# A change to a kernel

A Trainium2 kernel in raw Bass. Each change is traced through the code before it is run; then its result is given, and at the end why.

## The inputs

From the reference program:

~~~python
kernel_name = 'mk_conv_seq_d2_conv_nchw512_r4_e050a8'
~~~

The reference program's inputs, by name, type and shape:

~~~text
x: float32 [2, 128, 32, 32]
L0_conv_bn1_g: float32 [128]
L0_conv_bn1_b: float32 [128]
L0_conv_bn2_g: float32 [128]
L0_conv_bn2_b: float32 [128]
L0_conv_qw: float32 [8, 16, 16]
L0_conv_kw: float32 [8, 16, 16]
L0_conv_vw: float32 [8, 16, 16]
L0_conv_out_w: float32 [128, 128]
L0_conv_out_b: float32 [128]
L0_conv_off_dw_w: float32 [16, 1, 6, 6]
L0_conv_off_dw_b: float32 [16]
L0_conv_off_pw_w: float32 [2, 16]
L0_conv_cpb_w1: float32 [2, 32]
L0_conv_cpb_b1: float32 [32]
L0_conv_cpb_w2: float32 [32, 32]
L0_conv_cpb_b2: float32 [32]
L0_conv_cpb_w3: float32 [32, 1]
L0_conv_cpb_b3: float32 [1]
L0_conv_mlp_w1: float32 [512, 128]
L0_conv_mlp_b1: float32 [512]
L0_conv_mlp_w2: float32 [128, 512]
L0_conv_mlp_b2: float32 [128]
L1_conv_bn1_g: float32 [128]
L1_conv_bn1_b: float32 [128]
L1_conv_bn2_g: float32 [128]
L1_conv_bn2_b: float32 [128]
L1_conv_qw: float32 [8, 16, 16]
L1_conv_kw: float32 [8, 16, 16]
L1_conv_vw: float32 [8, 16, 16]
L1_conv_out_w: float32 [128, 128]
L1_conv_out_b: float32 [128]
L1_conv_off_dw_w: float32 [16, 1, 6, 6]
L1_conv_off_dw_b: float32 [16]
L1_conv_off_pw_w: float32 [2, 16]
L1_conv_cpb_w1: float32 [2, 32]
L1_conv_cpb_b1: float32 [32]
L1_conv_cpb_w2: float32 [32, 32]
L1_conv_cpb_b2: float32 [32]
L1_conv_cpb_w3: float32 [32, 1]
L1_conv_cpb_b3: float32 [1]
L1_conv_mlp_w1: float32 [512, 128]
L1_conv_mlp_b1: float32 [512]
L1_conv_mlp_w2: float32 [128, 512]
L1_conv_mlp_b2: float32 [128]
~~~

## The kernel

This version passes the check below. Parts that the changes do not touch are left out, as marked.

~~~python
from contextlib import ExitStack
import numpy as np
import concourse.bass as bass
from concourse import mybir
F32 = mybir.dt.float32
F32R = mybir.dt.float32r
BF16 = mybir.dt.bfloat16
ALU = mybir.AluOpType
ACT = mybir.ActivationFunctionType
AX_X = mybir.AxisListType.X
LAYERS, B, C, H, W = 2, 2, 128, 32, 32
G, DH = 8, 16
HW = H * W
KS, DF = 6, 4
HD = WD = 8
NKV = HD * WD
HID = 32
FF = 4 * C
OFF_SCALE = 4.0
EPS = 1e-05
PAD = H + 2
SEGS = LAYERS * B
PAIRS = G // 2
UNITS = SEGS * PAIRS
ROWS = CT = 4
STRIDES = 8
PHASES = 2 * UNITS
UNIT_STEPS = 2 * STRIDES
SEG_STEPS = PAIRS * UNIT_STEPS
ALL_STEPS = SEGS * SEG_STEPS
HALF = HW // 2
CHUNKS = HW // 128
MLP_PARTS = FF // 128
UPS = MLP_PARTS // 2
H1_BUFS = 3
H2_BUFS = 2
RING = 3
PRODUCTS = ((0, 0), (0, 1), (0, 2), (1, 0), (1, 1), (2, 0))
FY_ROWS = len(PRODUCTS) * CT
BIAS_ROWS = (FY_ROWS, FY_ROWS + 1, FY_ROWS + 2)
VEC = ["bn1_g", "bn1_b", "bn2_g", "bn2_b", "out_b", "mlp_b2", "dw_b", "w1x", "w1y", "b1", "b3"]
COLS, _at = {}, 0
for _name, _n in ([(v, 1) for v in VEC] + [("mlp_b1", 4), ("dw_w", KS * KS), ("pw", 2 * 2 * PAIRS), ("qw", 128)]
                  + [("kw", 128), ("vw", 128), ("out_w", 128), ("w2", 128), ("b2_row", 128), ("w3", STRIDES * 32),
                     ("mlp_w1", FF), ("mlp_w2", FF)]):
    COLS[_name] = (_at, _at + _n)
    _at += _n
WCOLS = _at
MLP_AT = COLS["mlp_w1"][0]
EARLY = COLS["qw"][1]
CONST, _at = {}, 0
for _name, _n in [("ident", 128), ("gridq", W), ("gridkv", 2), ("neg_x", 1), ("neg_y", CHUNKS), ("ones", 32), ("own", 2),
                  ("part", 3), ("is_bias", 1), ("own_key", 128)]:
    CONST[_name] = (_at, _at + _n)
    _at += _n
CCOLS = _at
BEFORE_SLOTS = {
    ("dve", "norm1", 0): 28, ("pe", "q", 0): 28, ("act", "q_out", 0): 28, ("pool", "conv_products", 0): 31,
    ("pool", "conv_products", 1): 31, ("dve", "conv_products", 0): 31, ("dve", "conv_products", 1): 32,
    ("pe", "image_t", 0): 30, ("act", "image_t_out", 0): 30, ("dve", "conv_sum", 0): 33,
    ("dve", "conv_sum", 1): 34, ("act", "conv_gelu", 0): 33, ("pe", "offset", 0): 35,
    ("act", "offset_tanh", 0): 35, ("dve", "positions", 0): 38, ("pe", "spread", 0): 37,
    ("act", "features", 0): 37, ("act", "spread_out", 0): 38, ("dve", "features_sign", 0): 40,
    ("act", "distances", 0): 39, ("act", "distances", 1): 40, ("act", "distances", 2): 41,
    ("act", "distances", 3): 42, ("dve", "hats", 0): 43, ("dve", "hats", 1): 45,
    ("pool", "hat_products", 0): 43, ("pool", "hat_products", 1): 45, ("dve", "hat_products", 0): 46,
    ("dve", "hat_products", 1): 47, ("pe", "sample", 0): 48, ("dve", "sample_out", 0): 50,
    ("pe", "keys_values", 0): 51, ("act", "keys_values_out", 0): 51,
}
AFTER_SLOTS = {
    ("pe", "attend", 0): 5, ("act", "attend_out", 0): 5, ("dve", "reciprocal", 0): 9, ("dve", "divide", 0): 12,
    ("pe", "project", 0): 12, ("dve", "residual1", 0): 14, ("pe", "mlp_up", 0): 14, ("act", "mlp_gelu", 0): 14,
    ("pe", "mlp_up", 1): 15, ("act", "mlp_gelu", 1): 15, ("pe", "mlp_down", 0): 17, ("dve", "residual2", 0): 19,
}
SOFTMAX_SLOTS = {("pe", "scores_t"): 2, ("dve", "score_max"): 4, ("act", "widen_max"): 3,
                 ("pe", "max_off"): 4, ("act", "exp"): 4}
TERMS_SLOT = 12
PROLOGUE = {
    "pe": ["q", "image_t", "offset", "spread", "u_rows"],
    "act": ["q_out", "image_t_out", "conv_gelu", "offset_tanh", "features", "spread_out"] + ["distances"] * 4,
    "dve": ["norm1", "w1y_rows", "conv_products", "conv_products", "conv_sum", "conv_sum", "positions", "features_sign",
            "fy_weights", "hidden_terms"],
    "pool": ["conv_products", "conv_products", "hat_products", "hat_products"],
}
LATE_SLOTS = {("dve", "hats", 0): 1, ("dve", "hats", 1): 1, ("dve", "hat_products", 0): 2, ("dve", "hat_products", 1): 2,
              ("pe", "sample", 0): 3, ("dve", "sample_out", 0): 4, ("pe", "keys_values", 0): 5,
              ("act", "keys_values_out", 0): 5}
QK_STRIDE = 6
def plan():
    at = {e: {} for e in ("pe", "act", "dve", "pool")}
    parts = {}
    for (engine, stage, part) in list(BEFORE_SLOTS) + list(AFTER_SLOTS):
        parts[engine, stage] = max(parts.get((engine, stage), 0), part + 1)
    def put(engine, step, stage, n):
        at[engine].setdefault(step, []).append((stage, n))
    for engine, stages in PROLOGUE.items():
        for k, stage in enumerate(stages):
            put(engine, -1, stage, stages[:k].count(stage))
    for (engine, stage, n), step in LATE_SLOTS.items():
        put(engine, step, stage, n)
    put("pe", 20, "u_rows", 1)
    put("dve", 21, "fy_weights", 1)
    for half in range(2 * SEGS):
        end = SEG_STEPS * (half // 2 + 1) - STRIDES * (1 - half % 2)
        for (engine, stage, part), step in AFTER_SLOTS.items():
            put(engine, end + step, stage, parts[engine, stage] * half + part)
    for phase in range(PHASES):
        for (engine, stage), step in SOFTMAX_SLOTS.items():
            put(engine, STRIDES * (phase + 1) + step, stage, phase)
    for unit in range(1, UNITS):
        put("dve", UNIT_STEPS * (unit - 1) + TERMS_SLOT, "hidden_terms", unit)
    for seg in range(1, SEGS):
        for (engine, stage, part), step in BEFORE_SLOTS.items():
            put(engine, SEG_STEPS * (seg - 1) + step, stage, parts[engine, stage] * seg + part)
    return at
PLAN = plan()
LAST_STEP = max(max(at) for at in PLAN.values())
RELEASES = {"spread": 2, "keys_values": 5, "attend": 2, "mlp_up": 2}
RING_STAGES = ("u_rows", "q", "image_t", "offset", "spread", "sample", "keys_values", "scores_t", "attend",
               "project", "mlp_up", "mlp_down")
def ring():
    order = [(s, n) for s, n in PLAN["pe"][-1] if s in RING_STAGES]
    for step in range(LAST_STEP + 1):
        if step < ALL_STEPS:
            order += [("z", 2 * step), ("z", 2 * step + 1)]
        order += [(s, n) for s, n in PLAN["pe"].get(step, []) if s in RING_STAGES]
    place, filled, emptied = {}, [0] * RING, [0] * RING
    for k, (stage, n) in enumerate(order):
        pair = k % RING
        before = emptied[pair]
        filled[pair] += 1
        emptied[pair] += RELEASES.get(stage, 1)
        place[stage, n] = (pair, filled[pair], before, emptied[pair])
    return place
PLACE = ring()
def build(nc, x_in, consts, weights, x_out, features_dram, fy_dram, reciprocals_dram):
    with ExitStack() as ctx:
        def sb(name, shape, dt=F32):
            return ctx.enter_context(nc.sbuf_tensor(name, shape, dt))
        def ps(name, n):
            return ctx.enter_context(nc.psum_tensor(name, [128, n], F32))
        def sem(name):
            return ctx.enter_context(nc.semaphore(name))
        const = sb("const", [128, CCOLS])
        wts = [sb(f"wts{l}", [128, WCOLS]) for l in range(LAYERS)]
        x = [sb(f"x{b}", [128, HW]) for b in range(B)]
        scale = sb("scale", [128, LAYERS, 2])
        work = sb("work", [128, HW])
        xn = xn2 = attended = work
        qpad = [sb(f"qpad{p}", [128, PAD, PAD]) for p in range(2)]
        image_t = sb("image_t", [128, CHUNKS, C])
        conv_prod = sb("conv_prod", [128, NKV, KS * KS])
        conv = sb("conv", [128, NKV])
        conv_act = sb("conv_act", [128, NKV])
        tanh = sb("tanh", [128, 2, PAIRS])
        coord = sb("coord", [128, 4, 2 * PAIRS])
        pos = sb("pos", [128, 2 * PAIRS, W])
        pos_log = pos_abs = sb("pos_abs", [128, 2 * PAIRS, W])
        feat = pos_sign = sb("pos_sign", [128, 2 * PAIRS, W])
        fy_part = [sb(f"fy_part{s}", [128, PAIRS, W], BF16) for s in range(3)]
        fy_rest = sb("fy_rest", [128, PAIRS, W])
        hat_x = sb("hat_x", [128, 512])
        big = sb("big", [128, MLP_PARTS * HW])
        mlp_h = big[:].rearrange("p (c n) -> p c n", n=HW)
        hat_y = big[:].rearrange("p (k n) -> p k n", k=CHUNKS)
        bilinear = hat_y
        att_sum = sb("att_sum", [128, HW])
        att_den = sb("att_den", [128, HW])
        packed_sums = sb("packed_sums", [128, G * HALF // 128])
        key_y = work[:, 0:512]
        sampled = sb("sampled", [128, 2, NKV])
        keys_t = [sb(f"keys_t{p}", [128, PAIRS, 128]) for p in range(2)]
        values = [sb(f"values{p}", [128, C]) for p in range(2)]
        hx = [sb(f"hx{p}", [128, CT, STRIDES, W]) for p in range(2)]
        hy = [sb(f"hy{p}", [128, CT, STRIDES, H]) for p in range(2)]
        fy = [sb(f"fy{p}", [128, STRIDES, H], BF16) for p in range(2)]
        h1 = [sb(f"h1_{k}", [128, CT, HALF]) for k in range(H1_BUFS)]
        h2 = [[sb(f"h2_{j}{k}", [128, ROWS // 2, HALF]) for k in range(H2_BUFS)] for j in range(2)]
        w1y_of_key = sb("w1y_of_key", [128, 128])
        u_full = sb("u_full", [128, 128])
        u_rest = sb("u_rest", [128, 128])
        u_part = [sb(f"u_part{s}", [128, 128], BF16) for s in range(3)]
        u_rows = [sb(f"u_rows{l}", [128, 128], BF16) for l in range(LAYERS)]
        neg_max = [sb(f"neg_max{k}", [128, CHUNKS]) for k in range(2)]
        neg_max_wide = sb("neg_max_wide", [128, CHUNKS, NKV], F32R)
        ident_r = sb("ident_r", [128, 128], F32R)
        probs = sb("probs", [128, PAIRS, HW])
        pairs = [ps(f"pair{k}", HW) for k in range(RING)]
        scores = [ps(f"scores{k}", HALF) for k in range(2)]
        const_loaded = sem("const_loaded")
        x_loaded = [sem(f"x_loaded{b}") for b in range(B)]
        early_loaded = [sem(f"early_loaded{l}") for l in range(LAYERS)]
        late_loaded = [sem(f"late_loaded{l}") for l in range(LAYERS)]
        setup_done = sem("setup_done")
        borders_zeroed = sem("borders_zeroed")
        ones_set = sem("ones_set")
        xn_ready = sem("xn_ready")
        conv_multiplied = [sem(f"conv_multiplied{k}") for k in range(2)]
        conv_ready = sem("conv_ready")
        gelu_ready = sem("gelu_ready")
        pos_ready = sem("pos_ready")
        logs_ready = sem("logs_ready")
        feat_ready = sem("feat_ready")
        feat_stored = sem("feat_stored")
        fy_ready = sem("fy_ready")
        fy_stored = sem("fy_stored")
        hats_ready = sem("hats_ready")
        hat_x_ready = sem("hat_x_ready")
        bilinear_ready = [sem(f"bilinear_ready{k}") for k in range(2)]
        distances_ready = sem("distances_ready")
        feat_loaded = [sem(f"feat_loaded{p}") for p in range(2)]
        fy_loaded = [sem(f"fy_loaded{p}") for p in range(2)]
        terms_ready = sem("terms_ready")
        w1y_ready = sem("w1y_ready")
        u_ready = sem("u_ready")
        pair_filled = [sem(f"pair_filled{k}") for k in range(RING)]
        pair_emptied = [sem(f"pair_emptied{k}") for k in range(RING)]
        h1_ready = sem("h1_ready")
        h1_used = sem("h1_used")
        bias_added = sem("bias_added")
        qk_added = sem("qk_added")
        scores_copied = sem("scores_copied")
        max_widened = sem("max_widened")
        max_taken_off = sem("max_taken_off")
        exp_ready = sem("exp_ready")
        sums_packed = sem("sums_packed")
        reciprocal_ready = sem("reciprocal_ready")
        reciprocals_stored = sem("reciprocals_stored")
        reciprocals_spread = sem("reciprocals_spread")
        attended_ready = sem("attended_ready")
        x1_ready = sem("x1_ready")
        xn2_ready = sem("xn2_ready")
        out_stored = sem("out_stored")
        dve_order = sem("dve_order")
        act_order = sem("act_order")
        def w(l, name):
            a, b = COLS[name]
            return wts[l][:, a:b]
        def cst(name):
            a, b = CONST[name]
            return const[:, a:b]
        def bank(h):
            return slice(HALF * h, HALF * (h + 1))
        def pair_of(stage, n):
            return pairs[PLACE[stage, n][0]]
        def wait_filled(engine, stage, n):
            pair, filled, _, _ = PLACE[stage, n]
            engine.wait_ge(pair_filled[pair], filled)
        def wait_emptied(engine, stage, n):
            pair, _, _, emptied = PLACE[stage, n]
            engine.wait_ge(pair_emptied[pair], emptied)
        def conv_product(engine, seg, oy):
            q = qpad[seg % 2][:]
            taps = w(seg // B, "dw_w").rearrange("p (a k) -> p a k", a=1).broadcast_to([128, WD, KS * KS])\
                .rearrange("p o (a b) -> p o a b", a=KS)
            window = bass.AP(tensor=q.tensor, offset=q.offset + DF * oy * PAD,
                             ap=[q.ap[0], [DF, WD], [PAD, KS], [1, KS]])
            out = conv_prod[:, WD * oy:WD * (oy + 1)].rearrange("p o (a b) -> p o a b", a=KS)
            return engine.tensor_tensor(out, window, taps, ALU.mult)
        block = ctx.enter_context(nc.Block())
        @block.sync
        def _(sp):
            def invert_sums(half):
                pair, _, _, emptied = PLACE["attend", half]
                sp.wait_ge(pair_emptied[pair], emptied - 1)
                n = packed_sums[:].shape[1]
                den = att_den[:, bank(half % 2)]
                src = bass.AP(tensor=den.tensor, offset=den.offset, ap=[[DH * den.ap[0][0], G], [n, HALF // n], [1, n]])
                sp.dma_start(packed_sums[:], src).then_inc(sums_packed, 16)
                sp.wait_ge(reciprocal_ready, half + 1)
                r = reciprocals_dram[half]
                sp.dma_start(bass.AP(tensor=r.tensor, offset=r.offset, ap=[[n, 128], [1, n]]), packed_sums[:])\
                    .then_inc(reciprocals_stored, 16)
                sp.wait_ge(reciprocals_stored, 16 * (half + 1))
                src = bass.AP(tensor=r.tensor, offset=r.offset, ap=[[HALF, G], [0, DH], [1, HALF]])
                sp.dma_start(den, src).then_inc(reciprocals_spread, 16)
            def store_features(seg):
                sp.wait_ge(feat_ready, seg + 1)
                sp.dma_start(features_dram[seg].rearrange("c u k q -> k (c u) q"), feat[:]).then_inc(feat_stored, 16)
            def store_fy(seg):
                sp.wait_ge(fy_ready, 3 * (seg + 1))
                for s in range(3):
                    sp.dma_start(fy_dram[seg, s].rearrange("u k q -> k u q"), fy_part[s][:]).then_inc(fy_stored, 16)
            def load_features(unit):
                seg, pair, p = unit // PAIRS, unit % PAIRS, unit % 2
                sp.wait_ge(feat_stored, 16 * (seg + 1))
                if unit >= 2:
                    sp.wait_ge(h1_ready, UNIT_STEPS * (unit - 1))
                for xy, dst in ((0, hx[p]), (1, hy[p])):
                    f = features_dram[seg, xy, pair]
                    for r in range(ROWS):
                        src = bass.AP(tensor=f.tensor, offset=f.offset + CT * STRIDES * r * W,
                                      ap=[[0, HID], [1, CT * STRIDES * W]])
                        sp.dma_start(dst[HID * r:HID * (r + 1)].rearrange("p c t q -> p (c t q)"), src)\
                            .then_inc(feat_loaded[p], 16)
            def load_fy(unit):
                seg, pair, p = unit // PAIRS, unit % PAIRS, unit % 2
                sp.wait_ge(fy_stored, 16 * 3 * (seg + 1))
                if unit < 2:
                    sp.wait_ge(ones_set, p + 1)
                else:
                    wait_filled(sp, "z", 2 * UNIT_STEPS * (unit - 1) - 1)
                for s in range(3):
                    d, at = fy_dram[seg, s, pair], [k for k, (part, _) in enumerate(PRODUCTS) if part == s]
                    for r in range(ROWS):
                        rows = slice(32 * r + CT * at[0], 32 * r + CT * (at[-1] + 1))
# ... lines 307 to 309 left out
            def store_out(half):
                b, h = half // 2 % B, half % 2
                wait_emptied(sp, "mlp_down", half)
                sp.dma_start(x_out[b][:, bank(h)], x[b][:, bank(h)]).then_inc(out_stored, 16)
# ... lines 314 to 320 left out
            for unit in range(UNITS):
                seg, pair = unit // PAIRS, unit % PAIRS
                if pair == 0:
                    store_features(seg)
                    load_features(unit)
                    store_fy(seg)
                else:
                    load_features(unit)
                load_fy(unit)
                if pair < 2 and seg:
                    invert_sums(2 * (seg - 1) + pair)
            store_out(2 * (SEGS - B))
            store_out(2 * (SEGS - B) + 1)
# ... lines 334 to 339 left out
        def _(pool):
            def conv_products(n):
                seg, part = n // 2, n % 2
                wait_emptied(pool, "q", seg)
                if seg:
                    pool.wait_ge(conv_ready, 2 * seg)
                for oy in (2 * part, 2 * part + 1):
                    conv_product(pool, seg, oy).then_inc(conv_multiplied[0], 1)
            def hat_products(n):
                seg, part = n // 2, n % 2
                pool.wait_ge(hats_ready, 2 * seg + 1)
                for k in (2 * part, 2 * part + 1):
                    pool.tensor_tensor(bilinear[:, k], hat_y[:, k], hat_x[:], ALU.mult).then_inc(bilinear_ready[0], 1)
            stages = {"conv_products": conv_products, "hat_products": hat_products}
            for p in range(2):
                pool.memset(qpad[p][:], 0.0).then_inc(borders_zeroed, 1)
# ... lines 356 to 358 left out
            pool.wait_ge(early_loaded[1], 16)
            for g in range(-1, LAST_STEP + 1):
                for name, n in PLAN["pool"].get(g, []):
                    stages[name](n)
        @block.scalar
        def _(act):
            def relu2(g, j):
                wait_filled(act, "z", 2 * g + j)
                if g >= H2_BUFS:
                    act.wait_ge(bias_added, g - H2_BUFS + 1 + j)
                emptied("z", 2 * g + j, act.activation(h2[j][g % H2_BUFS][:].rearrange("p r n -> p (r n)"),
                                                       pair_of("z", 2 * g + j)[:], ACT.Relu))
            def copy_scores(phase):
                unit, h = phase // 2, phase % 2
                seg = unit // PAIRS
                act.wait_ge(bias_added, STRIDES * (phase + 1) + 1)
                act.wait_ge(qk_added, phase + 1)
                if seg:
                    wait_filled(act, "attend", 2 * (seg - 1) + h)
                act.activation(probs[:, unit % PAIRS, bank(h)], scores[phase % 2][:], ACT.Identity, bias=w(seg // B, "b3"))\
                    .then_inc(scores_copied, 1)
            def ordered(ins):
                ordered.n += 1
                ins.then_inc(act_order, 1)
                act.wait_ge(act_order, ordered.n)
            ordered.n = 0
            def emptied(stage, n, ins):
                ins.then_inc(pair_emptied[PLACE[stage, n][0]], 1)
            def q_out(seg):
                if seg < 2:
                    act.wait_ge(borders_zeroed, 2)
                wait_filled(act, "q", seg)
                inner = qpad[seg % 2][:, 1:H + 1, 1:W + 1]
                emptied("q", seg, act.activation(inner, pair_of("q", seg)[:].rearrange("p (y x) -> p y x", y=H), ACT.Copy))
            def image_t_out(seg):
                wait_filled(act, "image_t", seg)
                emptied("image_t", seg, act.activation(image_t[:].rearrange("p k c -> p (k c)"), pair_of("image_t", seg)[:],
                                                       ACT.Copy))
            def conv_gelu(seg):
                act.wait_ge(conv_ready, 2 * (seg + 1))
                act.activation(conv_act[:], conv[:], ACT.Gelu, bias=w(seg // B, "dw_b")).then_inc(gelu_ready, 1)
            def offset_tanh(seg):
                wait_filled(act, "offset", seg)
                emptied("offset", seg, act.activation(tanh[:].rearrange("p c u -> p (c u)"),
                                                      pair_of("offset", seg)[:, 0:2 * PAIRS], ACT.Tanh))
            def features(seg):
                act.wait_ge(pos_ready, seg + 1)
                ordered(act.activation(pos_abs[:], pos[:], ACT.Abs))
                if seg:
                    act.wait_ge(feat_stored, 16 * seg)
                    act.wait_ge(fy_ready, 3 * seg)
                act.activation(pos_sign[:], pos[:], ACT.Sign).then_inc(logs_ready, 1)
                act.activation(pos_log[:], pos_abs[:], ACT.Ln, bias=1.0).then_inc(logs_ready, 1)
            def spread_out(seg):
                wait_filled(act, "spread", seg)
                here = pair_of("spread", seg)
                emptied("spread", seg, act.activation(hat_x[:], here[:, bank(0)], ACT.Abs, bias=cst("neg_x")))
                emptied("spread", seg, act.activation(key_y, here[:, bank(1)], ACT.Copy))
            def distances(n):
                wait_emptied(act, "spread", n // 4)
                for k in (2 * (n % 4), 2 * (n % 4) + 1):
                    act.activation(hat_y[:, k], key_y, ACT.Abs, bias=cst("neg_y")[:, k:k + 1]).then_inc(distances_ready, 1)
            def attend_out(half):
                wait_filled(act, "attend", half)
                here, h = pair_of("attend", half), half % 2
                emptied("attend", half, act.activation(att_den[:, bank(h)], here[:, bank(0)], ACT.Copy))
                emptied("attend", half, act.activation(att_sum[:, bank(h)], here[:, bank(1)], ACT.Copy))
            def keys_values_out(seg):
                wait_filled(act, "keys_values", seg)
                here = pair_of("keys_values", seg)
                for u in range(PAIRS):
                    rows = slice(32 * u, 32 * (u + 1))
                    emptied("keys_values", seg, act.activation(keys_t[seg % 2][rows, u], here[rows, 0:128], ACT.Copy,
                                                               scale=DH ** -0.5))
                emptied("keys_values", seg, act.activation(values[seg % 2][:], here[:, HALF:HALF + C], ACT.Copy))
            def widen_max(phase):
                wait_emptied(act, "scores_t", phase)
                if phase:
                    act.wait_ge(max_taken_off, phase)
                act.activation(neg_max_wide[:], neg_max[phase % 2][:].unsqueeze(2).broadcast_to([128, CHUNKS, NKV]), ACT.Copy)\
                    .then_inc(max_widened, 1)
            def exp(phase):
                unit, h = phase // 2, phase % 2
                act.wait_ge(max_taken_off, phase + 1)
                act.activation(probs[:, unit % PAIRS, bank(h)], scores[phase % 2][:], ACT.Exp, bias=w(unit // PAIRS // B, "b3"))\
                    .then_inc(exp_ready, 1)
            def mlp_gelu(n):
                half, part = n // UPS, n % UPS
                wait_filled(act, "mlp_up", n)
                for k in range(2):
                    c = 2 * part + k
                    emptied("mlp_up", n, act.activation(mlp_h[:, c, bank(half % 2)], pair_of("mlp_up", n)[:, bank(k)], ACT.Gelu,
                                                        bias=w(half // 2 // B, "mlp_b1")[:, c:c + 1]))
            stages = {"q_out": q_out, "image_t_out": image_t_out, "conv_gelu": conv_gelu,
                      "offset_tanh": offset_tanh, "features": features, "spread_out": spread_out,
                      "distances": distances, "attend_out": attend_out,
                      "keys_values_out": keys_values_out, "exp": exp, "widen_max": widen_max,
# ... lines 456 to 459 left out
            act.wait_ge(early_loaded[0], 16)
            for name, n in PLAN["act"][-1]:
                stages[name](n)
            for g in range(LAST_STEP + 1):
                if g == SEG_STEPS // 2:
                    act.wait_ge(early_loaded[1], 16)
                if 1 <= g <= ALL_STEPS:
                    relu2(g - 1, 1)
                if g < ALL_STEPS:
                    relu2(g, 0)
                if g > STRIDES and g % STRIDES == 1 and g <= ALL_STEPS + 1:
                    copy_scores(g // STRIDES - 1)
                for name, n in PLAN["act"].get(g, []):
                    stages[name](n)
        @block.vector
        def _(dve):
            def ordered(ins):
                ordered.n += 1
                ins.then_inc(dve_order, 1)
                dve.wait_ge(dve_order, ordered.n)
            ordered.n = 0
            def emptied(stage, n, ins):
                ins.then_inc(pair_emptied[PLACE[stage, n][0]], 1)
            def first_layer(g):
                unit, h, t = g // UNIT_STEPS, g // STRIDES % 2, g % STRIDES
                if g >= H1_BUFS:
                    dve.wait_ge(h1_used, g - H1_BUFS + 1)
                if g % UNIT_STEPS == 0:
                    dve.wait_ge(terms_ready, 2 * (unit + 1))
                ys = slice(H // 2 * h, H // 2 * (h + 1))
                dve.tensor_tensor(h1[g % H1_BUFS][:].rearrange("p c (y x) -> p c y x", x=W),
                                  hx[unit % 2][:, :, t].unsqueeze(2).broadcast_to([128, CT, H // 2, W]),
                                  hy[unit % 2][:, :, t, ys].unsqueeze(3).broadcast_to([128, CT, H // 2, W]), ALU.max)\
                    .then_inc(h1_ready, 1)
            def norm1(seg):
                l, b = seg // B, seg % B
                if seg < B:
                    dve.wait_ge(x_loaded[b], 16)
                else:
                    for h in range(2):
                        wait_emptied(dve, "mlp_down", 2 * (seg - B) + h)
                if seg:
                    dve.wait_ge(distances_ready, CHUNKS * seg)
                dve.tensor_scalar(xn[:], x[b][:], scale[:, l, 0:1], w(l, "bn1_b"), ALU.mult, ALU.add)\
                    .then_inc(xn_ready, 1)
            def conv_products(n):
                seg, part = n // 2, n % 2
                wait_emptied(dve, "q", seg)
                for oy in (HD // 2 + 2 * part, HD // 2 + 2 * part + 1):
                    conv_product(dve, seg, oy).then_inc(conv_multiplied[1], 1)
            def conv_sum(n):
                seg, part = n // 2, n % 2
                dve.wait_ge(conv_multiplied[part], HD // 2 * (seg + 1))
                if seg >= 1:
                    dve.wait_ge(gelu_ready, seg)
                s = slice(NKV // 2 * part, NKV // 2 * (part + 1))
                dve.tensor_reduce(conv[:, s], conv_prod[:, s], AX_X, ALU.add).then_inc(conv_ready, 1)
            def positions(seg):
# ... lines 518 to 524 left out
                ordered(dve.tensor_scalar(coord[:, 1], coord[:, 0], 2.0, 1.0 / (HD - 1), ALU.mult, ALU.mult))
                ordered(dve.tensor_scalar(coord[:, 2], coord[:, 1], -1.0, None, ALU.add))
                ordered(dve.tensor_scalar(coord[:, 1], coord[:, 2], 1.0, W / 2.0, ALU.add, ALU.mult))
                ordered(dve.tensor_scalar(coord[:, 3], coord[:, 1], -0.5, None, ALU.add))
                dve.tensor_tensor(pos[:], cst("gridq").unsqueeze(1).broadcast_to([128, 2 * PAIRS, W]),
                                  coord[:, 2].unsqueeze(2).broadcast_to([128, 2 * PAIRS, W]), ALU.subtract)\
                    .then_inc(pos_ready, 1)
            def features_sign(seg):
                dve.wait_ge(logs_ready, 2 * (seg + 1))
                dve.tensor_tensor(feat[:], pos_sign[:], pos_log[:], ALU.mult).then_inc(feat_ready, 1)
# ... lines 535 to 544 left out
            def w1y_rows(l):
                dve.wait_ge(late_loaded[l], 16)
                if l:
                    wait_filled(dve, "u_rows", l - 1)
                dve.tensor_scalar(w1y_of_key[:], cst("own_key"), w(l, "w1y"), None, ALU.mult).then_inc(w1y_ready, 1)
            def fy_weights(l):
                wait_filled(dve, "u_rows", l)
# ... lines 552 to 558 left out
                ordered(dve.tensor_tensor(u_part[2][:], u_rest[:], u_part[1][:], ALU.subtract))
                ordered(dve.tensor_scalar(u_full[:], u_part[0][:], cst("part")[:, 0:1], None, ALU.mult))
                ordered(dve.scalar_tensor_tensor(out=u_rest[:], in0=u_part[1][:], scalar=cst("part")[:, 1:2], in1=u_full[:],
                                                 op0=ALU.mult, op1=ALU.add))
# ... lines 563 to 566 left out
            def hats(n):
                dve.wait_ge(distances_ready, CHUNKS // 2 * (n + 1))
                if n % 2 == 0:
                    dve.tensor_scalar(hat_x[:], hat_x[:], 1.0, 1.0, ALU.min, ALU.subtract).then_inc(hat_x_ready, 1)
                    dve.wait_ge(hat_x_ready, n // 2 + 1)
                y = hat_y[:, 4 * (n % 2):4 * (n % 2) + 4]
                dve.tensor_scalar(y, y, 1.0, 1.0, ALU.min, ALU.subtract).then_inc(hats_ready, 1)
            def hat_products(n):
                seg, part = n // 2, n % 2
                dve.wait_ge(hats_ready, 2 * seg + 2)
                for k in (CHUNKS // 2 + 2 * part, CHUNKS // 2 + 2 * part + 1):
                    dve.tensor_tensor(bilinear[:, k], hat_y[:, k], hat_x[:], ALU.mult).then_inc(bilinear_ready[1], 1)
            def sample_out(seg):
                wait_filled(dve, "sample", seg)
                if seg >= 1:
                    wait_filled(dve, "keys_values", seg - 1)
                emptied("sample", seg, dve.tensor_tensor(
                    sampled[:], pair_of("sample", seg)[:, 0:128].rearrange("p (h k) -> p h k", h=2),
                    cst("own").unsqueeze(2).broadcast_to([128, 2, NKV]), ALU.mult))
            def hidden_terms(unit):
                l, p = unit // PAIRS // B, unit % 2
                dve.wait_ge(feat_loaded[p], 16 * 2 * ROWS * (unit // 2 + 1))
                dve.tensor_scalar(hx[p][:], hx[p][:], w(l, "w1x"), w(l, "b1"), ALU.mult, ALU.add).then_inc(terms_ready, 1)
                dve.tensor_scalar(hy[p][:], hy[p][:], w(l, "w1y"), -1.0, ALU.mult, ALU.mult).then_inc(terms_ready, 1)
            def score_max(phase):
                wait_filled(dve, "scores_t", phase)
                if phase >= 2:
                    dve.wait_ge(max_widened, phase - 1)
                emptied("scores_t", phase, dve.tensor_reduce(
                    neg_max[phase % 2][:], pair_of("scores_t", phase)[:, 0:HALF].rearrange("p (n j) -> p n j", j=NKV), AX_X,
                    ALU.max, negate=True))
            def reciprocal(half):
                dve.wait_ge(sums_packed, 16 * (half + 1))
                dve.reciprocal(packed_sums[:], packed_sums[:]).then_inc(reciprocal_ready, 1)
            def divide(half):
                here = bank(half % 2)
                dve.wait_ge(reciprocals_spread, 16 * (half + 1))
                wait_emptied(dve, "attend", half)
                if half // 2 + 1 < SEGS:
                    dve.wait_ge(distances_ready, CHUNKS * (half // 2 + 2))
                dve.tensor_tensor(attended[:, here], att_sum[:, here], att_den[:, here], ALU.mult).then_inc(attended_ready, 1)
            def residual1(half):
                l, b, here = half // 2 // B, half // 2 % B, bank(half % 2)
                wait_filled(dve, "project", half)
                emptied("project", half, dve.scalar_tensor_tensor(
                    out=x[b][:, here], in0=pair_of("project", half)[:, 0:HALF], scalar=w(l, "out_b"), in1=x[b][:, here],
                    op0=ALU.add, op1=ALU.add))
                wait_emptied(dve, "project", half)
                dve.tensor_scalar(xn2[:, here], x[b][:, here], scale[:, l, 1:2], w(l, "bn2_b"), ALU.mult, ALU.add)\
                    .then_inc(xn2_ready, 1)
            def residual2(half):
                l, b, here = half // 2 // B, half // 2 % B, bank(half % 2)
                wait_filled(dve, "mlp_down", half)
                emptied("mlp_down", half, dve.scalar_tensor_tensor(
                    out=x[b][:, here], in0=pair_of("mlp_down", half)[:, 0:HALF], scalar=w(l, "mlp_b2"), in1=x[b][:, here],
                    op0=ALU.add, op1=ALU.add))
            def set_up(l):
                dve.wait_ge(early_loaded[l], 16)
                for k, name in ((0, "bn1_g"), (1, "bn2_g")):
                    ordered(dve.tensor_scalar(scale[:, l, k:k + 1], w(l, name), float(1.0 / np.sqrt(1.0 + EPS)), None,
                                              ALU.mult))
            stages = {"norm1": norm1, "conv_sum": conv_sum, "positions": positions, "fy_weights": fy_weights,
                      "features_sign": features_sign, "hats": hats, "w1y_rows": w1y_rows, "conv_products": conv_products,
                      "hat_products": hat_products, "sample_out": sample_out, "hidden_terms": hidden_terms,
                      "score_max": score_max, "divide": divide, "reciprocal": reciprocal,
# ... lines 632 to 636 left out
            set_up(0)
            for name, n in PLAN["dve"][-1]:
                stages[name](n)
            set_up(1)
            for g in range(LAST_STEP + 1):
                if g < ALL_STEPS:
                    first_layer(g)
                for name, n in PLAN["dve"].get(g, []):
                    stages[name](n)
        @block.tensor
        def _(pe):
            def key_rows(r):
                return slice(32 * r, 32 * (r + 1))
            def z_of(g, r):
                return pair_of("z", 2 * g + r // 2)[:, bank(r % 2)]
            def correction(g, r, **flags):
                unit, h, t = g // UNIT_STEPS, g // STRIDES % 2, g % STRIDES
                y = fy[unit % 2][key_rows(r), t, H // 2 * h:H // 2 * (h + 1)]
                return pe.matmul(z_of(g, r), u_rows[unit // PAIRS // B][key_rows(r)],
                                 y.unsqueeze(2).broadcast_to([32, H // 2, W]), **flags)
            def corrections(g):
                if g:
                    correction(g - 1, 2, start=False, stop=True)
                    filled("z", 2 * (g - 1) + 1, correction(g - 1, 3, start=False, stop=True))
                if g < ALL_STEPS:
                    unit = g // UNIT_STEPS
                    if g % UNIT_STEPS == 0:
                        pe.wait_ge(fy_loaded[unit % 2], 16 * 3 * ROWS * (unit // 2 + 1))
                        pe.wait_ge(u_ready, unit // PAIRS // B + 1)
                    turn("z", 2 * g)
                    correction(g, 0, start=True, stop=False)
                    correction(g, 1, start=True, stop=False)
            def layer2(g):
                l = g // UNIT_STEPS // PAIRS // B
                turn("z", 2 * g + 1)
                pe.wait_ge(h1_ready, g + 1)
                for r in range(ROWS):
                    for c in range(CT):
                        ins = pe.matmul(z_of(g, r)[32 * c:32 * (c + 1)], w(l, "w2")[key_rows(r), key_rows(r)],
                                        h1[g % H1_BUFS][key_rows(r), c], start=r >= 2, stop=r < 2)
                    if r == 1:
                        filled("z", 2 * g, ins)
                ins.then_inc(h1_used, 1)
            def layer3(g):
                for step, rows in ((g - 1, (0, 1)), (g - 2, (2, 3))):
                    if not 0 <= step < ALL_STEPS:
                        continue
                    phase, t = step // STRIDES, step % STRIDES
                    l = step // (SEG_STEPS * B)
                    if t == 0 and phase >= 2:
                        pe.wait_ge(exp_ready, phase - 1)
                    wait_emptied(pe, "z", 2 * step + rows[0] // 2)
                    for r in rows:
                        ins = pe.matmul(scores[phase % 2][32 * r:32 * (r + 1)], w(l, "w3")[:, 32 * t:32 * (t + 1)],
                                        h2[rows[0] // 2][step % H2_BUFS][:, r % 2], start=t == 0, stop=t == STRIDES - 1,
                                        skip_group_check=True)
                ins.then_inc(bias_added, 1)
            def queries_keys(phase):
                unit, h = phase // 2, phase % 2
                seg, u = unit // PAIRS, unit % PAIRS
                wait_emptied(pe, "keys_values", seg)
                for c in range(CT):
                    k = slice(32 * c, 32 * (c + 1))
                    ins = pe.matmul(scores[phase % 2][k], keys_t[seg % 2][:, u, k],
                                    qpad[seg % 2][:, 1 + H // 2 * h:1 + H // 2 * (h + 1), 1:W + 1],
                                    start=False, stop=False, skip_group_check=True)
                ins.then_inc(qk_added, 1)
            def turn(stage, n):
                pair, _, before, _ = PLACE[stage, n]
                if before:
                    pe.wait_ge(pair_emptied[pair], before)
            def filled(stage, n, ins):
                ins.then_inc(pair_filled[PLACE[stage, n][0]], 1)
            def u_of_layer(l):
                pe.wait_ge(late_loaded[l], 16)
                pe.wait_ge(w1y_ready, l + 1)
                turn("u_rows", l)
                filled("u_rows", l, pe.matmul(pair_of("u_rows", l)[:, 0:128], w1y_of_key[:], w(l, "w2"), start=True, stop=True))
            def q(seg):
                pe.wait_ge(xn_ready, seg + 1)
                turn("q", seg)
                for h in range(2):
                    ins = pe.matmul(pair_of("q", seg)[:, bank(h)], w(seg // B, "qw"), xn[:, bank(h)], start=True, stop=True)
                filled("q", seg, ins)
            def image_transpose(seg):
                turn("image_t", seg)
                for k in range(CHUNKS):
                    s = slice(128 * k, 128 * (k + 1))
                    ins = pe.transpose(pair_of("image_t", seg)[:, s], xn[:, s], cst("ident"))
                filled("image_t", seg, ins)
            def offset(seg):
                pe.wait_ge(gelu_ready, seg + 1)
                turn("offset", seg)
                pw = w(seg // B, "pw").rearrange("p (h n) -> p h n", h=2)
                for h in range(2):
                    ins = pe.matmul(pair_of("offset", seg)[NKV * h:NKV * (h + 1), 0:2 * PAIRS], conv_act[:], pw[:, h],
                                    start=True, stop=True)
                filled("offset", seg, ins)
            def spread(seg):
                pe.wait_ge(pos_ready, seg + 1)
                turn("spread", seg)
                for n in range(2 * PAIRS):
                    ins = pe.matmul(pair_of("spread", seg)[:, 128 * n:128 * (n + 1)],
                                    coord[:, 3, n:n + 1].broadcast_to([128, 128]), cst("ident"), start=True, stop=True)
                filled("spread", seg, ins)
            def sample(seg):
                wait_emptied(pe, "image_t", seg)
                for k in range(2):
                    pe.wait_ge(bilinear_ready[k], 4 * (seg + 1))
                turn("sample", seg)
                for k in range(CHUNKS):
                    for u in range(PAIRS):
                        ins = pe.matmul(pair_of("sample", seg)[32 * u:32 * (u + 1), 0:128],
                                        image_t[:, k, 32 * u:32 * (u + 1)],
                                        bilinear[:, k, 128 * u:128 * (u + 1)], start=k == 0, stop=k == CHUNKS - 1)
                filled("sample", seg, ins)
            def keys_values(seg):
                wait_emptied(pe, "sample", seg)
                turn("keys_values", seg)
                s = sampled[:].rearrange("p h k -> p (h k)")
                here = pair_of("keys_values", seg)
                pe.matmul(here[:, 0:128], w(seg // B, "kw"), s, start=True, stop=True)
                filled("keys_values", seg, pe.matmul(here[:, HALF:HALF + C], s, w(seg // B, "vw"), start=True, stop=True))
            def scores_transpose(phase):
                unit, h = phase // 2, phase % 2
                pe.wait_ge(scores_copied, phase + 1)
                turn("scores_t", phase)
                for k in range(CHUNKS // 2):
                    s = slice(128 * k, 128 * (k + 1))
                    ins = pe.transpose(pair_of("scores_t", phase)[:, s], probs[:, unit % PAIRS, bank(h)][:, s], cst("ident"))
                filled("scores_t", phase, ins)
            def max_off(phase):
                pe.wait_ge(max_widened, phase + 1)
                for k in range(CHUNKS // 2):
                    ins = pe.matmul(scores[phase % 2][:, 128 * k:128 * (k + 1)],
                                    neg_max_wide[:, 2 * k:2 * (k + 1)].rearrange("p n j -> p (n j)"),
                                    ident_r[:], start=False, stop=True, skip_group_check=True)
                ins.then_inc(max_taken_off, 1)
            def attend(half):
                seg, h = half // 2, half % 2
                pe.wait_ge(exp_ready, 2 * PAIRS * (seg + 1) - 1 + h)
                turn("attend", half)
                for k, of in enumerate((lambda u: cst("ones"), lambda u: values[seg % 2][:, 32 * u:32 * (u + 1)])):
                    for u in range(PAIRS):
                        ins = pe.matmul(pair_of("attend", half)[32 * u:32 * (u + 1), bank(k)], of(u),
                                        probs[:, u, bank(h)], start=True, stop=True)
                filled("attend", half, ins)
            def project(half):
                pe.wait_ge(attended_ready, half + 1)
                turn("project", half)
                filled("project", half, pe.matmul(pair_of("project", half)[:, 0:HALF], w(half // 2 // B, "out_w"),
                                                  attended[:, bank(half % 2)], start=True, stop=True))
            def mlp_up(n):
                half, part = n // UPS, n % UPS
                pe.wait_ge(xn2_ready, half + 1)
                turn("mlp_up", n)
                for k in range(2):
                    c = 2 * part + k
                    ins = pe.matmul(pair_of("mlp_up", n)[:, bank(k)], w(half // 2 // B, "mlp_w1")[:, 128 * c:128 * (c + 1)],
                                    xn2[:, bank(half % 2)], start=True, stop=True)
                filled("mlp_up", n, ins)
            def mlp_down(half):
                turn("mlp_down", half)
                for part in range(UPS):
                    wait_emptied(pe, "mlp_up", UPS * half + part)
                for c in range(MLP_PARTS):
                    ins = pe.matmul(pair_of("mlp_down", half)[:, 0:HALF], w(half // 2 // B, "mlp_w2")[:, 128 * c:128 * (c + 1)],
                                    mlp_h[:, c, bank(half % 2)], start=c == 0, stop=c == MLP_PARTS - 1)
                filled("mlp_down", half, ins)
            stages = {"u_rows": u_of_layer, "q": q, "image_t": image_transpose, "offset": offset, "spread": spread,
                      "sample": sample, "keys_values": keys_values, "scores_t": scores_transpose, "max_off": max_off,
                      "attend": attend, "project": project, "mlp_up": mlp_up, "mlp_down": mlp_down}
            pe.wait_ge(const_loaded, 16)
            pe.wait_ge(early_loaded[0], 16)
            for name, n in PLAN["pe"][-1]:
                stages[name](n)
            pe.wait_ge(setup_done, 1)
            for g in range(LAST_STEP + 1):
                if g == SEG_STEPS // 2:
                    pe.wait_ge(early_loaded[1], 16)
                    pe.wait_ge(late_loaded[1], 16)
                if g <= ALL_STEPS:
                    corrections(g)
                if g < ALL_STEPS:
                    layer2(g)
                if 1 <= g <= ALL_STEPS + 1:
                    layer3(g)
                    if (g - 1) % STRIDES == QK_STRIDE:
                        queries_keys((g - 1) // STRIDES)
                for name, n in PLAN["pe"].get(g, []):
                    stages[name](n)
def lay_out_weights(get):
    out = np.zeros((128, WCOLS), np.float32)
    def put(name, a):
        lo, hi = COLS[name]
        out[:, lo:hi] = np.reshape(a, (128, hi - lo))
    for name in ("bn1_g", "bn1_b", "bn2_g", "bn2_b", "out_b", "mlp_b2"):
        put(name, get(name))
    put("dw_b", np.tile(get("off_dw_b"), G))
    put("w1x", np.tile(get("cpb_w1")[0], ROWS))
    put("w1y", np.tile(get("cpb_w1")[1], ROWS))
    put("b1", np.tile(get("cpb_b1"), ROWS))
    put("b2_row", np.broadcast_to(np.tile(get("cpb_b2"), CT), (128, 128)))
    put("b3", np.tile(get("cpb_b3"), 128))
    put("mlp_b1", get("mlp_b1").reshape(MLP_PARTS, 128).T)
    put("dw_w", np.tile(get("off_dw_w").reshape(DH, KS * KS), (G, 1)))
    pw = np.zeros((G, DH, 2, 2, PAIRS), np.float32)
    for g in range(G):
        pw[g, :, g % 2, :, g // 2] = get("off_pw_w").T
    put("pw", pw)
    for name, key in (("qw", "qw"), ("kw", "kw"), ("vw", "vw")):
        a = np.zeros((G, DH, G, DH), np.float32)
        for g in range(G):
            a[g, :, g, :] = get(key)[g].T
        put(name, a)
    put("out_w", get("out_w").T)
    w2 = np.zeros((ROWS, HID, ROWS, HID), np.float32)
    w3 = np.zeros((CT, HID, STRIDES, 32), np.float32)
    for r in range(ROWS):
        w2[r, :, r, :] = get("cpb_w2")
    for c in range(CT):
        for t in range(STRIDES):
            w3[c, :, t, STRIDES * c + t] = get("cpb_w3")[:, 0]
    put("w2", w2)
    put("w3", w3)
    put("mlp_w1", get("mlp_w1").T)
    put("mlp_w2", get("mlp_w2").reshape(C, MLP_PARTS, 128).transpose(2, 1, 0))
    return out
def constants():
    out = np.zeros((128, CCOLS), np.float32)
    p = np.arange(128)
    def put(name, a):
        lo, hi = CONST[name]
        out[:, lo:hi] = a
    put("ident", np.eye(128))
    grid = (np.float32(2.0) * np.arange(W, dtype=np.float32) / np.float32(W - 1) - np.float32(1.0)).astype(np.float32)
    put("gridq", np.broadcast_to(grid, (128, W)))
    put("gridkv", np.stack([p % NKV % WD, p % NKV // WD], 1))
    put("neg_x", -(p % W)[:, None])
    put("neg_y", -4 * np.arange(CHUNKS)[None, :] - (p // W)[:, None])
    put("ones", p[:, None] // NKV == np.arange(32)[None, :] // DH)
    put("own", (p // DH % 2)[:, None] == np.arange(2)[None, :])
    row = p % 32
    of = np.full(32, -1)
    for k, (_, t) in enumerate(PRODUCTS):
        of[CT * k:CT * (k + 1)] = t
    for t, k in enumerate(BIAS_ROWS):
        of[k] = t
    put("part", of[row][:, None] == np.arange(3)[None, :])
    put("is_bias", ((row >= BIAS_ROWS[0]) & (row <= BIAS_ROWS[-1]))[:, None])
    put("own_key", (row < FY_ROWS)[None, :] & (row % CT == (p // HID)[:, None]))
    return out
def kernel(**inputs):
    import concourse.bacc as bacc
    from concourse.bass_utils import run_bass_kernel_spmd
    nc = bacc.Bacc("TRN2", target_bir_lowering=False, num_devices=1)
    weights = np.zeros((LAYERS, 128, WCOLS), np.float32)
    for l in range(LAYERS):
        weights[l] = lay_out_weights(lambda name: np.asarray(inputs[f"L{l}_conv_{name}"]))
    arrays = {"x_dram": np.ascontiguousarray(np.asarray(inputs["x"]).reshape(B, C, HW)),
              "consts_dram": constants(), "weights_dram": weights}
    args = [nc.dram_tensor(n, a.shape, F32, kind="ExternalInput").ap() for n, a in arrays.items()]
    out = nc.dram_tensor("out_dram", (B, C, HW), F32, kind="ExternalOutput").ap()
    features = nc.dram_tensor("features_dram", (SEGS, 2, PAIRS, 2 * NKV, W), F32, kind="Internal").ap()
    fy_parts = nc.dram_tensor("fy_dram", (SEGS, 3, PAIRS, 2 * NKV, H), BF16, kind="Internal").ap()
    reciprocals = nc.dram_tensor("reciprocals_dram", (2 * SEGS, G, HALF), F32, kind="Internal").ap()
    build(nc, *args, out, features, fy_parts, reciprocals)
    r = run_bass_kernel_spmd(nc, [arrays], core_ids=[0])
    return r.results[0]["out_dram"].reshape(B, C, H, W)
~~~

## The check

Each version is built for the chip and then run in the instruction-level simulator with its race detector on. The run must end, and the outputs must be finite and agree with the reference within bounds. A version can fail by a data race, a semaphore race, a deadlock, NaN or inf, wrong values, a read of memory that it has not written, or a refusal by the build. The simulator fills memory that was never written with NaN and refuses most reads of bytes that still belong to an earlier tile.

## Change 1, to the kernel above

~~~diff
--- before.py
+++ after.py
@@ -60,7 +60,7 @@
     ("pe", "image_t", 0): 30, ("act", "image_t_out", 0): 30, ("dve", "conv_sum", 0): 33,
     ("dve", "conv_sum", 1): 34, ("act", "conv_gelu", 0): 33, ("pe", "offset", 0): 35,
     ("act", "offset_tanh", 0): 35, ("dve", "positions", 0): 38, ("pe", "spread", 0): 37,
-    ("act", "features", 0): 37, ("act", "spread_out", 0): 38, ("dve", "features_sign", 0): 40,
+    ("act", "features", 0): 37, ("act", "spread_out", 0): 37, ("dve", "features_sign", 0): 40,
     ("act", "distances", 0): 39, ("act", "distances", 1): 40, ("act", "distances", 2): 41,
     ("act", "distances", 3): 42, ("dve", "hats", 0): 43, ("dve", "hats", 1): 45,
     ("pool", "hat_products", 0): 43, ("pool", "hat_products", 1): 45, ("dve", "hat_products", 0): 46,
@@ -119,18 +119,23 @@
 RING_STAGES = ("u_rows", "q", "image_t", "offset", "spread", "sample", "keys_values", "scores_t", "attend",
                "project", "mlp_up", "mlp_down")
 def ring():
-    order = [(s, n) for s, n in PLAN["pe"][-1] if s in RING_STAGES]
-    for step in range(LAST_STEP + 1):
-        if step < ALL_STEPS:
-            order += [("z", 2 * step), ("z", 2 * step + 1)]
-        order += [(s, n) for s, n in PLAN["pe"].get(step, []) if s in RING_STAGES]
+    free = list(range(RING))
     place, filled, emptied = {}, [0] * RING, [0] * RING
-    for k, (stage, n) in enumerate(order):
-        pair = k % RING
+    def fill(stage, n):
+        pair = free.pop(0)
         before = emptied[pair]
         filled[pair] += 1
         emptied[pair] += RELEASES.get(stage, 1)
         place[stage, n] = (pair, filled[pair], before, emptied[pair])
+        return pair
+    second = None
+    for step in range(-1, LAST_STEP + 1):
+        first = fill("z", 2 * step) if 0 <= step < ALL_STEPS else None
+        behind, second = second, fill("z", 2 * step + 1) if 0 <= step < ALL_STEPS else None
+        free += [pair for pair in (behind, first) if pair is not None]
+        for stage, n in PLAN["pe"].get(step, []):
+            if stage in RING_STAGES:
+                free.append(fill(stage, n))
     return place
 PLACE = ring()
 def build(nc, x_in, consts, weights, x_out, features_dram, fy_dram, reciprocals_dram):
@@ -819,12 +824,12 @@
                     corrections(g)
                 if g < ALL_STEPS:
                     layer2(g)
+                for name, n in PLAN["pe"].get(g, []):
+                    stages[name](n)
                 if 1 <= g <= ALL_STEPS + 1:
                     layer3(g)
                     if (g - 1) % STRIDES == QK_STRIDE:
                         queries_keys((g - 1) // STRIDES)
-                for name, n in PLAN["pe"].get(g, []):
-                    stages[name](n)
 def lay_out_weights(get):
     out = np.zeros((128, WCOLS), np.float32)
     def put(name, a):
~~~

### Trace

1. Hunks in order.
 - `BEFORE_SLOTS`: act `spread_out` moves from step 38 to 37 of the previous segment. It touches `hat_x`, `key_y` (that is `work[:, 0:512]`) and two `pair_emptied` increments.
 - `ring()`: `k % RING` becomes a free list over the three pairs. It changes every `PLACE` tuple, so the values behind `pair_filled`, `pair_emptied` and `turn`.
 - PE main loop: the planned stages run after `layer2(g)` and before `layer3(g)` and `queries_keys`.

2. Does the list run dry, and does fill order match PE order? The prologue fills q, image_t, offset, spread, u_rows on pairs 0,1,2,0,1, leaving free=[2,0,1].
 - Step 0: z0→2, z1→0, free=[1,2].
 - Step 1: z2→1, z3→2, z1's pair returns, free=[0,1].
 - Step 2: z4→0, z5→1, free=[2,0].
 - Step 3: z6→2, z7→0, free=[1,2], sample→1, free=[2,1].
 - Step 4: z8→2, z9→1.
 Two pops always meet at least two entries. At step 256 both z are None, the last second half returns, and free holds three. The conditional expression binds only to the second tuple element, so `behind` is the old `second`. PE issues `turn` for z 2g, then z 2g+1, then stages, which is the same order.

3. Can a pair be handed out while its z is unfinished? z 2g+1 gets its last correction in `corrections(g+1)`. The list returns it as `behind` in step g+1, after that correction. A stage in step g+1 takes exactly this pair, and `turn` waits for `relu2(g,1)`, the first work of act step g+1. Every refill waits for `before`, the sum of all earlier releases, so counts on one pair cannot be met by a later occupant. This place is sound.

4. How many ring stages fall in one step? Modulo 64, scores_t is at 2,10,...,58; the next segment's stages at 28,30,35,37,48,51; the after stages at 61,4,6,7,9 and 5,12,14,15,17; u_rows 1 at 20; the late ones at 3 and 5 only in segment 0. There is never more than one, so no stage waits for another stage of its own step. After a stage the list is [first z pair, stage pair], and z 2(g+1)+1 takes the stage pair, where the old ring reused it only at z 2(g+2).

5. Question: does this earlier reuse deadlock where DVE empties the pair two steps later? Take scores_t at g=10. z23 shares its pair, so PE stops at `turn` in `layer2(11)` until `score_max` in DVE step 12. `first_layer(12)` waits `h1_used >= 10`, given by layer2(0..9), already issued. Act meanwhile finishes relu2(10,1), since `corrections(11)` filled it, and stops at relu2(11,0). So DVE work up to step 12 must need neither act stages from 11 on nor later PE work. In segment 0 the planned DVE work of steps 11 and 12 is only `score_max` and, behind it, `hidden_terms`. In later segments step 11 has residual2 (mlp_down filled at PE 9), and step 12 has divide first. Divide needs `reciprocals_spread`, fed by attend_out (act 5), reciprocal (DVE 9) and an SP queue whose last gates are `h1_ready` 64s and z of step 64s-1. All are in the past.

6. The same test for the others.
 - scores_t at 2: DVE 4 runs divide(even), then score_max; attend was emptied at act 61, reciprocal ran at step 1.
 - scores_t at 34: DVE 36; conv_sum at 33 and 34 needs Pool and DVE products and the previous segment's `conv_gelu`.
 - scores_t at 42: DVE 43 hats(0) needs 4 distances, act steps 39 and 40.
 - sample at 48: PE stops in layer2(49), sample_out is DVE 50, and first_layer(50) needs h1_used 48.
 - project at 4 or 12: residual1 at DVE 6 or 14 needs only project filled.
 - mlp_down at 9 or 17: residual2 at DVE 11 or 19.
 - u_rows 1 at 20: fy_weights at DVE 21. Its releasing line is left out, as is part of `positions`; nothing printed ties either to newly delayed work.
 These are stalls, not cycles.

7. Stages emptied by act. For attend, q, image_t, offset, keys_values and mlp_up, act empties in step g. It gets there because `layer2(g)` filled z 2g. At 35 and 51 `widen_max` comes first on act and waits for DVE 36 and 52, but PE had already needed those same `score_max` releases for z 2g+1. Spread at 37 would have been the exception: PE stops in layer2(38), so relu2(38,0) could never be filled before a spread_out planned for act 38. The move to 37 puts both releases ahead of that relu2. `features` stands earlier in that list and waits `pos_ready` plus the previous segment's `feat_stored` and `fy_ready`, not PE 38. Spread itself waits for DVE 38, whose first_layer needs layer2(35) only.

8. Does the earlier spread_out overwrite live bytes? `wait_filled(act, "spread", seg)` follows q and image_t on PE. The Trainium skill's tensor-engine page says matmuls complete in program order, so their reads of `work` are finished. Old `hat_x` readers precede `sample` of the previous segment through both `bilinear_ready` waits.

9. Does any stage need the `layer3(g)` now behind it?
 - Act `copy_scores` at g=8k+1 waits `bias_added >= g`, hence layer3(g). PE's only stage there is mlp_down at 9 or 17. It needs mlp_gelu from act two steps earlier and a pair emptied by relu2(g-1,1), which precedes copy_scores on act.
 - scores_t at 8k+2 needs copy_scores, met by layer3(8k+1) one PE step before.
 - relu2(g,0) waits `bias_added >= g-1`, and relu2(g-1,1) the same. Both come from the previous PE step.
 - exp at act 8k+4 waits for max_off, which now comes earlier.
 - keys_values at 5 precedes queries_keys(0) at g=7.

10. Do the moved writes upset `scores`? max_off(p) runs at 8p+12 on `scores[p%2]`, while layer3 there writes phase p+1 in the other bank. The group of phase p+2 begins after `exp_ready >= p+1`. The Trainium skill's PSUM page limits a first_mm clear to its own bank and written quadrants, so max_off keeps its bits. The `h2` reads keep `wait_emptied(pe, "z", ...)`, and the overwrites keep `bias_added`.

11. Tail: copy_scores(31) at act 257 needs layer3(257), with no PE stage in step 257. scores_t(31) follows at 258. From there no z competes for the ring, and fills still wait on `before`.

12. No fault emerged. The riskiest new access is z 2(g+1)+1 on the pair of a stage that DVE empties two steps later. It is closed by `dve.wait_ge(h1_used, g - H1_BUFS + 1)`, which lets DVE run far enough ahead, and for spread by the slot 37. The forecast is a pass, with the remaining risk in a missed wait cycle.

Verdict before the run: it passes the check (chance of passing: 88 in 100).

### Result

The version passed the check. It also gave the right result on a Trainium2 chip.

## Why change 1 passed

A near version deadlocked:

~~~text
DeadlockException: Deadlock detected!
simulate(): machine quiescent with 15 timeline(s) still parked — deadlock:
  Core 0: PE waits for ACT, ACT waits for PE.
  Core 0: PE is stuck at I-4937 (EventSemaphore, just before kernel.py:680): pair_emptied2 (Sem138) is 30 and must be >= 32. ACT I-902 (Activation, kernel.py:420) would add 1, but comes 2 instructions after I-899, where ACT is stuck; 186 more instructions wo
~~~

From that version to this one:

~~~diff
--- before.py
+++ after.py
@@ -61,5 +61,5 @@
     ("dve", "conv_sum", 1): 34, ("act", "conv_gelu", 0): 33, ("pe", "offset", 0): 35,
     ("act", "offset_tanh", 0): 35, ("dve", "positions", 0): 38, ("pe", "spread", 0): 37,
-    ("act", "features", 0): 37, ("act", "spread_out", 0): 38, ("dve", "features_sign", 0): 40,
+    ("act", "features", 0): 37, ("act", "spread_out", 0): 37, ("dve", "features_sign", 0): 40,
     ("act", "distances", 0): 39, ("act", "distances", 1): 40, ("act", "distances", 2): 41,
     ("act", "distances", 3): 42, ("dve", "hats", 0): 43, ("dve", "hats", 1): 45,
~~~

The easiest place to break was `spread`. `ring()` now hands a stage's pair to `z` 2(g+1)+1, so `turn("z", 2 * g + 1)` in `layer2` of the next step waits for that stage's releases. `RELEASES` gives `spread` two, both made by act's `spread_out`. PE issues `spread` at step 37 and then stops in `layer2(38)`, before the matmuls that fill z 76. Act must therefore release the pair before `relu2(38, 0)`, whose `wait_filled` needs z 76. `("act", "spread_out", 0): 37` puts both releases in act step 37, before that relu. Positions, which spread needs, runs in DVE step 38, and `first_layer(38)` asks only for `h1_used` 36, given by `layer2` up to step 35.

The near version had 38 there. Its message shows PE needing `pair_emptied2` 32 with 30 present: exactly two short. Act's I-902, which would add 1, sits 2 instructions after I-899, where act is stuck. The message does not name the stages; likely they are `spread_out` and the z 76 wait of `relu2(38, 0)`. "PE waits for ACT, ACT waits for PE" is that cycle, and the slot is the only difference. The rule comes from the code: in-order streams, and a release must not stand behind a wait that needs the released pair. The chip's right result was reported separately.

The trace in hindsight. The forecast was right. Step 7 decided it: with `spread_out` at act 38, "relu2(38,0) could never be filled", and the near version's run bears this out. One comparison in step 4 is false: "the old ring reused it only at z 2(g+2)". With `k % RING` the third fill after a stage reuses its pair; when step g+1 also holds a ring stage, as `mlp_up` at 6 and 7, that stage takes it. Step 1 also overstates: the new `ring()` does not change "every `PLACE` tuple". The prologue stages, z 0 to z 8 and the first `sample` keep their tuples, and the first to differ is z 9 (pair 1 in place of 0). The verdict rests on neither. The u_rows case in step 6 leaned on left-out parts of `fy_weights` and `positions`; the pass settles in the simulator that no wait cycle hid there.

To carry over. When a pair ring is changed so that a stage's pair is refilled sooner, check for each stage that the engine releasing it reaches every release before any wait on work the filling engine issues after the new `turn`.
